# A change to a kernel

A Trainium2 kernel in raw Bass. Each change is traced through the code before it is run; then its result is given, and at the end why.

## The inputs

From the reference program:

~~~python
kernel_name = 'mk_conv_attn_hybrid_d4_conv_nhwc256_r4_d57b45'
~~~

The reference program's inputs, by name, type and shape:

~~~text
x: float32 [32, 16, 16, 64]
L0_conv_Wq: float32 [64, 64]
L0_conv_bq: float32 [64]
L0_conv_Wk: float32 [64, 64]
L0_conv_bk: float32 [64]
L0_conv_Wv: float32 [64, 64]
L0_conv_bv: float32 [64]
L0_conv_Wo: float32 [64, 64]
L0_conv_bo: float32 [64]
L0_conv_logit_scale: float32 [8, 1, 1]
L0_conv_cpb_w1: float32 [128, 2]
L0_conv_cpb_b1: float32 [128]
L0_conv_cpb_w2: float32 [8, 128]
L1_conv_Wr: float32 [64, 16]
L1_conv_br: float32 [16]
L1_conv_gamma: float32 [16]
L1_conv_beta: float32 [16]
L1_conv_mean: float32 [16]
L1_conv_var: float32 [16]
L1_conv_Ws: float32 [16, 144]
L1_conv_bs: float32 [144]
L1_conv_Wi: float32 [64, 64]
L1_conv_bi: float32 [64]
L2_attn_W_qkv: float32 [64, 192]
L2_attn_b_qkv: float32 [192]
L2_attn_W_out: float32 [64, 64]
L2_attn_b_out: float32 [64]
L2_ffn_Wr: float32 [64, 8]
L2_ffn_br: float32 [8]
L2_ffn_W1: float32 [8, 64, 128]
L2_ffn_b1: float32 [8, 128]
L2_ffn_W2: float32 [8, 128, 64]
L2_ffn_b2: float32 [8, 64]
L2_ffn_gamma: float32 [64]
L2_ffn_beta: float32 [64]
L3_attn_w_norm1: float32 [64]
L3_attn_w_qkv: float32 [64, 192]
L3_attn_w_out: float32 [64, 64]
L3_attn_b_out: float32 [64]
L3_attn_w_norm2: float32 [64]
L3_ffn_router_w: float32 [8, 64]
L3_ffn_w1: float32 [8, 682, 64]
L3_ffn_w2: float32 [8, 64, 682]
L3_ffn_w3: float32 [8, 682, 64]
~~~

## The kernel

This version passes the check below. Parts that the changes do not touch are left out, as marked.

~~~python
import concourse.bass as bass
from concourse import mybir
from contextlib import ExitStack
import numpy as np
F32, F16 = mybir.dt.float32, mybir.dt.float16
I32, U32 = mybir.dt.int32, mybir.dt.uint32
ALU = mybir.AluOpType
ACT = mybir.ActivationFunctionType
AX = mybir.AxisListType.X
B, HH, WW, C = 32, 16, 16, 64
HALF = B // 2
N = HH * WW
P = 2 * C
COLS = HALF * N
CHUNK = 512
NCH = COLS // CHUNK
# ... lines 17 to 19 left out
PAIRS = COLS // WT
# ... lines 21 to 24 left out
RR, KK, PH = 16, 9, HH + 2
E, FH = 8, 128
HB, NHB = 114, 6
# ... lines 28 to 34 stand in the diff
NT = (4 * COLS + E * (SLOTS - 1)) // SLOTS
CAP = 2 * COLS + SLOTS
EMPTY = 7
EARLY = 6
MATS = ["ident", "pair", "head", "wq0", "wk0", "wv0", "mean", "centre", "sum", "stack", "wo0",
         "wi1", "wr1", "wq2t", "wk2t", "wv2", "wo2",
# ... lines 41 to 47 stand in the diff
M = {n: i for i, n in enumerate(MATS)}
V = {n: i for i, n in enumerate(VECS)}
STEPS = {
# ... lines 51 to 83 left out
CHUNKS = {
# ... lines 85 to 89 left out
    "act_keys": ["k4_exp", "v4_kept", "q4_exp"],
    "act_mixed": ["z4_ln", "z4", "m4_sq", "m4_ln", "m4_rstd"],
    "act_routed": ["a5_sq", "a5_ln", "a5_rstd", "r5_exp", "xtok", "rows5_high"],
# ... lines 93 to 103 stand in the diff
        sems = {}
        def S(step):
            name = PLACE.get(step, (step, 0))[0]
            if name not in sems:
                sems[name] = nc.alloc_semaphore(name)
            return sems[name]
        def when(step, n):
            return S(step), PLACE.get(step, (step, 0))[1] + n
        def S4(op):
            return S(TURN[op][0])
        def chunk(op, c):
            name, i, n = TURN[op]
            return S(name), n * c + i + 1
# ... lines 117 to 123 stand in the diff
        big = sb("big", [P, 11136])
        KVS = sb("KVS", [P, HALF, 128])
        KSS = sb("KSS", [P, HALF, 128])
        l2w = sb("l2w", [P, E * NHB * C])
        up2 = l2w[:, 0:E * FH].bitcast(F16).rearrange("p (e v n) -> p e v n", e=E, v=2)
        down2 = l2w[:, E * FH:E * FH + 3 * E * C].bitcast(F16)
        expert2 = ctx.enter_context(nc.sbuf_tensor("expert2", [1, HALF], I32))
        index = ctx.enter_context(nc.sbuf_tensor("index", [P, 2, 2 * TILES], U32))
        ident16 = ctx.enter_context(nc.sbuf_tensor("ident16", [P, 136], F16))
        expert = ctx.enter_context(nc.sbuf_tensor("expert", [1, (NT + 1) // ROUND], I32))
        rows = sb("rows", [P, 2, 128])
        mats = sb("mats", [P, len(MATS), 128])
        vecs = sb("vecs", [P, len(VECS)])
        small = sb("small", [P, 1024])
        bank = [ctx.enter_context(nc.psum_tensor(f"bank{i}", [P, CHUNK], F32)) for i in range(NCH)]
        def mat(name):
            return mats[:, M[name], :]
        def vec(name, n=1):
            return vecs[:, V[name]:V[name] + n]
        def ch(t, c, p0=0, p1=P):
            return t[p0:p1, c * CHUNK:(c + 1) * CHUNK]
        VX = big[:, 0:PAIRS * HP * VW].rearrange("p (n w) -> p n w", w=VW)
        o = PAIRS * HP * VW
        BM16 = big[:, o:o + NWIN * 512].bitcast(F16).rearrange("p (w v n) -> p w v n", w=NWIN, v=2)
# ... lines 148 to 161 left out
        taps16 = big[:, o:o + KK * 64].bitcast(F16).rearrange("p (t n) -> p t n", t=KK)
        o += KK * 64
        wexp16 = big[:, o:o + KK * 64].bitcast(F16).rearrange("p (t n) -> p t n", t=KK)
        A16 = [t[:, :, :].rearrange("p b n -> p (b n)").bitcast(F16) for t in (KVS, KSS)]
        wv16 = l2w[:, 0:128].bitcast(F16).rearrange("p (v n) -> p v n", v=2)
        stage = sb("stage", [P, 4608])
# ... lines 168 to 238 left out
        def gn_scalar(act, t):
            act.wait_ge(*when(t + "_var", 1))
            nc.scalar.activation(gsd, gvar, ACT.Ln, bias=vec("eps5")).then_inc(S(t + "_sd"), 1)
# ... lines 242 to 266 left out
        def ln_scalar(act, t, eps):
            act.preload_act_table_set("natural_log_exp_and_others")
            def rstd(c):
                act.wait_ge(*when(t + "_var", c + 1))
                nc.scalar.activation(ch(T2, c), bank[4 + c % 3][:, :], ACT.Ln, bias=vec(eps)).then_inc(S(t + "_ln"), 1)
                act.wait_ge(*when(t + "_ln", c + 1))
                nc.scalar.activation(ch(T2, c), ch(T2, c), ACT.Exp, scale=-0.5).then_inc(S(t + "_rstd"), 1)
            for c in range(NCH):
                act.wait_ge(*when(t + "_cen", c + 1))
                nc.scalar.activation(ch(T2, c), bank[c % 4][:, :], ACT.Square).then_inc(S(t + "_sq"), 1)
# ... lines 277 to 279 left out
        def ln_vector(dve, t, dst):
            for c in range(NCH):
                dve.wait_ge(*when(t + "_rstd", c + 1))
                nc.vector.tensor_tensor(ch(dst, c), bank[c % 4][:, :], ch(T2, c), ALU.mult).then_inc(S(t), 1)
        def rms_scalar(act, t, src, ready, eps):
            for c in range(NCH):
                act.wait_ge(*when(ready, c + 1))
                nc.scalar.activation(ch(T2, c), ch(src, c), ACT.Square).then_inc(S(t + "_sq"), 1)
            for c in range(NCH):
                act.wait_ge(*when(t + "_ms", c + 1))
                nc.scalar.activation(ch(T2, c), bank[c][:, :], ACT.Ln, bias=vec(eps)).then_inc(S(t + "_ln"), 1)
                act.wait_ge(*when(t + "_ln", c + 1))
                nc.scalar.activation(ch(T2, c), ch(T2, c), ACT.Exp, scale=-0.5).then_inc(S(t + "_rstd"), 1)
# ... lines 293 to 345 left out
        route = sb("route", [HALF, 512])
# ... lines 347 to 353 left out
        half16 = KSS[:, 0, :].bitcast(F16).rearrange("p (h n) -> p h n", h=2)
        X16 = [T2[:, 2048 * v:2048 * v + 2048].bitcast(F16) for v in range(2)]
        XS2 = [T4[:, 2048 * h:2048 * h + 2048].bitcast(F16) for h in range(2)]
# ... lines 357 to 361 left out
        big16 = big[:, :].bitcast(F16)
        ups = big16[:, 0:E * 4 * HID3].rearrange("p (e v n) -> p e v n", e=E, v=4)
# ... lines 364 to 374 stand in the diff
        KVR = [KVSf[:, 256 * i:256 * i + 256].rearrange("p (b n) -> p b n", b=2) for i in range(2)]
        KSR = [KVSf[:, 512 + 256 * i:768 + 256 * i].rearrange("p (b n) -> p b n", b=2) for i in range(2)]
        VR = [KSSf[:, 128 + 528 * i:656 + 528 * i].rearrange("p (j n) -> p j n", n=132) for i in range(2)]
        before16, ones16 = (rows[:, i, 0:64].bitcast(F16) for i in range(2))
        gates5 = small[:, 0:128].rearrange("p (k n) -> p k n", k=2)
        lg5, e5, work5, one5a, one5b, prod5 = (small[:, 128 + 64 * i:192 + 64 * i].rearrange("p (n e) -> p n e", e=E)
                                               for i in range(6))
        max5, sum5s, best5, slot5 = (small[:, 512 + 8 * i:520 + 8 * i] for i in range(4))
        base5 = [small[:, 544 + 8 * i:552 + 8 * i] for i in range(2)]
        sel16 = small[:, 560:592].bitcast(F16)
        nt5, end5, end5b, delta5 = (small[:, 728 + 8 * i:736 + 8 * i] for i in range(4))
# ... lines 386 to 393 stand in the diff
        XT = [s16[:, o + SLOTS * i:o + SLOTS * (1 + i)] for i in range(2)]
        HI5 = [s16[0:HB, o + SLOTS * (2 + i):o + SLOTS * (3 + i)] for i in range(3)]
        LO5 = [s16[0:HB, o + SLOTS * (5 + i):o + SLOTS * (6 + i)] for i in range(3)]
        S5 = [T3[0:HB, SLOTS * i:SLOTS * i + SLOTS] for i in range(3)]
        H5 = [T3[0:HB, SLOTS * (3 + i):SLOTS * (4 + i)] for i in range(3)]
        Y5 = [stage[:, 2624 + 256 * i:2880 + 256 * i].rearrange("p (i c) -> p i c", c=C) for i in range(2)]
        HID = [stage[:, 256 * i:256 * i + 256] for i in range(4)]
        HID_HI = [stage[:, 1024 + 128 * i:1152 + 128 * i].bitcast(F16) for i in range(4)]
        HID_LO = [stage[:, 1536 + 128 * i:1664 + 128 * i].bitcast(F16) for i in range(4)]
        MIX = [stage[:, 2048 + 256 * i:2304 + 256 * i] for i in range(2)]
        CAPACITY = float(-(-B * N * 5 // 4 // E))
        block = ctx.enter_context(nc.Block())
        @block.sync
        def _(sp):
            sp.dma_start(T2[0:2, 0:TBL], feats_d).then_inc(S("loaded_feats"), 16)
            sp.dma_start(cw1, cw1_d).then_inc(S("loaded_feats"), 16)
            sp.dma_start(vecs[:, :], vecs_d).then_inc(S("loaded_vecs"), 16)
            sp.dma_start(mats[:, 0:EARLY, :], mats_d[:, 0:EARLY, :]).then_inc(S("loaded_early"), 16)
            for i in range(4):
                cut = slice(i * COLS // 4, (i + 1) * COLS // 4)
# ... lines 414 to 416 left out
            sp.dma_start(X[:, :], xi_d).then_inc(S("loaded_xi"), 16)
# ... lines 418 to 421 left out
            sp.dma_start(w1l2, w1l2_d).then_inc(S("loaded_l2"), 16)
            sp.dma_start(w2l2, w2l2_d).then_inc(S("loaded_l2"), 16)
# ... lines 424 to 426 left out
            for i in range(2 * E):
                if i >= 2:
                    sp.wait_ge(*when("ups_split", 2 * (i - 1)))
                sp.dma_start(WS5[i % 2], (w1l3_d, w3l3_d)[i % 2][:, i // 2, :]).then_inc(S(f"loaded_l3_{i % 2}"), 16)
            sp.wait_ge(*when("y3_kept", HALF))
            for e in range(E):
                i = 2 * E + e
# ... lines 434 to 449 stand in the diff
            sp.wait_ge(*when("tiles5", 1))
# ... lines 451 to 459 stand in the diff
            for b in range(1, NT // ROUND):
                for r in range(2):
                    load5(b * 2 + r, r)
# ... lines 463 to 480 stand in the diff
            pool.wait_ge(*when("ident16", 1))
            pool.wait_ge(*when("ident16_pad", 1))
# ... lines 483 to 490 left out
            for c in range(NCH):
                nc.gpsimd.tensor_copy(ch(A16[0], c), ch(A, c)).then_inc(S("a16_high"), 1)
                pool.wait_ge(*when("a16_high", c + 1))
                nc.gpsimd.tensor_tensor(ch(A16[1], c), ch(A, c), ch(A16[0], c), ALU.subtract) \
# ... lines 495 to 500 left out
            for w in range(NWIN):
                nc.gpsimd.tensor_tensor(ch(T4, w).rearrange("p (h k) -> p h k", h=HEADS),
                                        ch(T4, 7).rearrange("p (h k) -> p h k", h=HEADS),
                                        wmask[:, w, :].unsqueeze(1).broadcast_to([P, HEADS, WT]),
                                        ALU.add).then_inc(S("bm_split"), 1)
                pool.wait_ge(*when("bm_split", 3 * w + 1))
                nc.gpsimd.tensor_copy(BM16[:, w, 0, :], ch(T4, w)).then_inc(S("bm_split"), 1)
                pool.wait_ge(*when("bm_split", 3 * w + 2))
                nc.gpsimd.tensor_tensor(BM16[:, w, 1, :], ch(T4, w), BM16[:, w, 0, :], ALU.subtract) \
                    .then_inc(S("bm_split"), 1)
            def stage_keys(k, w):
# ... lines 512 to 517 left out
                nc.gpsimd.tensor_tensor(QB[s].rearrange("p (h q) -> p h q", h=2),
                                        T1[:, bass.ds(n * WT, WT)].unsqueeze(1).broadcast_to([P, 2, WT]),
                                        vec("half0", 2).unsqueeze(2).broadcast_to([P, 2, WT]),
                                        ALU.mult).then_inc(S("l0_staged"), 1)
                nc.gpsimd.tensor_tensor(KX[s].rearrange("p (h k) -> p h k", h=HEADS),
                                        T2[:, bass.ds(n * WT, WT)].unsqueeze(1).broadcast_to([P, HEADS, WT]),
                                        hmask.unsqueeze(2).broadcast_to([P, HEADS, WT]),
# ... lines 525 to 561 left out
                split5(i)
            for c in range(NCH):
                pool.wait_ge(*when("x16_high", c + 1))
# ... lines 565 to 589 stand in the diff
                send5(c, 1, 0)
                send5(c, 1, 1)
            def ids5(t):
                if t >= 4:
# ... lines 594 to 606 stand in the diff
                n = t * NHB + k
                pool.wait_ge(*when("high5", n + 1))
# ... lines 609 to 611 left out
            for t in range(NT + 1):
# ... lines 613 to 616 left out
                if t < NT:
                    low5_pool(t, 5)
                if t >= 1:
# ... lines 620 to 638 stand in the diff
            dve.wait_ge(*when("loaded_vecs", 16))
            nc.vector.tensor_tensor(hmask, mats[:, M["head"], 0:64:8], mats[:, M["head"], 64:128:8],
                                    ALU.add).then_inc(S("hmask"), 1)
            nc.vector.tensor_copy(ident16[:, 0:128], mat("ident")).then_inc(S("ident16"), 1)
            nc.vector.tensor_scalar(lsc, vec("ls0"), float(np.log(np.float32(100.0))), None, ALU.min) \
# ... lines 644 to 671 left out
            for i in range(2):
                rows_ = bank[2 + i][:, :].rearrange("p (k v h) -> p v h k", v=2, h=HEADS)
                to = ch(T4, 7).rearrange("p (h k) -> p h k", h=HEADS)[:, :, 32 * i:32 * i + 32]
# ... lines 675 to 677 left out
            for t, T in (("q", T1), ("k", T2)):
# ... lines 679 to 841 left out
            for c in range(NCH - 2, NCH):
                dve.wait_ge(*when("q2_rs", c + 1))
                nc.vector.tensor_tensor(ch(T2, c), ch(T2, c), ch(T1, c), ALU.mult).then_inc(S("q2_ready"), 1)
# ... lines 845 to 848 left out
            nc.vector.tensor_copy(half16, mats[:, M["half0"]:M["half0"] + 2, :]).then_inc(S("half16"), 1)
# ... lines 850 to 855 left out
            def link(instruction):
                links[0] += 1
                instruction.then_inc(S("link"), 1)
                dve.wait_ge(*when("link", links[0]))
# ... lines 860 to 898 left out
            for k, (one, g) in enumerate(((o13, s2a), (o23, s2b))):
                for h in range(2):
                    nc.vector.tensor_tensor(
                        odiag.rearrange("p (b h k e) -> p b h k e", h=2, k=2, e=E)[:, :, h, k, :],
                        eye.unsqueeze(2).broadcast_to([HALF, HALF, E]),
                        one[:, h, :].unsqueeze(1).broadcast_to([HALF, HALF, E]), ALU.mult).then_inc(S("r3_hot"), 1)
                nc.vector.tensor_tensor(kdiag.rearrange("p (b h k) -> p b h k", h=2, k=2)[:, :, :, k],
                                        eye.unsqueeze(2).broadcast_to([HALF, HALF, 2]),
                                        g.unsqueeze(1).broadcast_to([HALF, HALF, 2]), ALU.mult).then_inc(S("r3_hot"), 1)
# ... lines 908 to 941 left out
            for h in range(2):
                q = slice(64 * h, 64 * h + 64)
                nc.vector.tensor_tensor(tb[q], g4[q, :, h, :],
                                        vec("b2_0", E)[q, :].unsqueeze(1).broadcast_to([64, HALF, E]), ALU.mult) \
# ... lines 946 to 948 left out
            def mix3(b, p):
                dve.wait_ge(*when("down3", 4 * (b + 1)))
                at_ = bass.ds(b * N, N)
                for i in range(2):
                    nc.vector.scalar_tensor_tensor(MIX[p], bank[4 + p][:, i * N:(i + 1) * N],
                                                   gate2[:, bass.ds(b * 2 + i, 1)], MIX[p] if i else A[:, at_],
                                                   ALU.mult, ALU.add).then_inc(S("mix3"), 1)
                    dve.wait_ge(*when("mix3", 2 * b + i + 1))
                nc.vector.tensor_scalar(T1[:, at_], MIX[p], y2b[:, bass.ds(b, 1)], None, ALU.add) \
# ... lines 958 to 971 left out
            for c in range(NCH):
                dve.wait_ge(*when("l3_rstd", c + 1))
                nc.vector.tensor_tensor(ch(T3, c), bank[c % 4][:, :], ch(T2, c), ALU.mult).then_inc(S("l3"), 1)
                dve.wait_ge(*when("l3", c + 1))
                nc.vector.scalar_tensor_tensor(ch(X, c), ch(T3, c), vec("ga3"), ch(X, c), ALU.mult, ALU.add) \
                    .then_inc(S("x4_part"), 1)
                dve.wait_ge(*when("x4_part", c + 1))
                nc.vector.tensor_scalar(ch(X, c), ch(X, c), vec("be3"), None, ALU.add).then_inc(S("x4_ready"), 1)
            nc.vector.tensor_copy(before16, mat("before")).then_inc(S("counting"), 1)
            nc.vector.memset(ones16, 1.0).then_inc(S("counting"), 1)
            for i in range(2):
# ... lines 983 to 990 stand in the diff
            def n4_vector(c):
                dve.wait_ge(*chunk("n4_rstd", c))
                nc.vector.scalar_tensor_tensor(ch(T1, c), T2P[c], vec("n14"), ch(A, c), ALU.mult, ALU.mult) \
# ... lines 994 to 1010 left out
            def ks4_spread(c):
# ... lines 1012 to 1014 left out
                nc.vector.tensor_tensor(KSR[c % 2], sums4(c)[:, :, 128:129].broadcast_to([P, 2, 128]),
                                        mat("head").unsqueeze(1).broadcast_to([P, 2, 128]), ALU.mult) \
                    .then_inc(S4("ks4_kept"), 1)
            def kv4_masked(c):
                nc.vector.tensor_tensor(KVR[c % 2], sums4(c)[:, :, 0:128],
                                        mat("head").unsqueeze(1).broadcast_to([P, 2, 128]), ALU.mult) \
# ... lines 1021 to 1025 left out
            def h4_vector(c):
                dve.wait_ge(*chunk("o4_proj", c))
                nc.vector.scalar_tensor_tensor(ch(T4, c), bank[4][:, :], vec("bo4"), ch(A, c), ALU.add, ALU.add) \
                    .then_inc(S4("h4"), 1)
            def m4_vector(c):
# ... lines 1031 to 1033 left out
                nc.vector.tensor_tensor(ch(T4, c), ch(T4, c), T2P[c], ALU.mult).then_inc(S4("m4"), 1)
                dve.wait_ge(*chunk("m4", c))
                nc.vector.tensor_tensor(ch(X, c), ch(X, c), ch(T4, c), ALU.add).then_inc(S4("x5_ready"), 1)
            def a5_vector(c):
                dve.wait_ge(*chunk("a5_rstd", c))
                nc.vector.tensor_tensor(ch(A, c), bank[6][:, :], T2P[c], ALU.mult).then_inc(S4("a5"), 1)
# ... lines 1040 to 1042 left out
            def kept5(c):
                dve.wait_ge(*chunk("r5_logits", c))
                nc.vector.tensor_copy(lg5, bank[7][:, 0:64].rearrange("p (n e) -> p n e", e=E)) \
                    .then_inc(S4("r5_kept"), 1)
                dve.wait_ge(*chunk("r5_kept", c))
                link(nc.vector.tensor_reduce(max5, lg5, AX, ALU.max))
                nc.vector.tensor_tensor(e5, lg5, spread(max5), ALU.subtract).then_inc(S4("r5_in"), 1)
                dve.wait_ge(*chunk("r5_in", c))
            def first5(c):
                link(nc.vector.tensor_tensor(one5a, lg5, spread(max5), ALU.is_ge))
# ... lines 1053 to 1055 left out
            def second5(c):
                dve.wait_ge(*chunk("r5_exp", c))
                link(nc.vector.scalar_tensor_tensor(work5, one5a, -4.0, e5, ALU.mult, ALU.add))
                link(nc.vector.tensor_reduce(max5, work5, AX, ALU.max))
                link(nc.vector.tensor_tensor(one5b, work5, spread(max5), ALU.is_ge))
# ... lines 1061 to 1063 left out
                nc.vector.tensor_tensor(sel16.rearrange("p (n e) -> p n e", e=E), one5a, one5b, ALU.add) \
                    .then_inc(S4("sel5"), 1)
            def low5_rows(c):
                dve.wait_ge(*chunk("rows5_high", c))
                link(nc.vector.tensor_copy(dest5[:, 8 * c:8 * c + 8], dest5f[:, 8 * c:8 * c + 8]))
                r = rows5v[:, 8 * c:8 * c + 8]
                nc.vector.tensor_tensor(r[:, :, C:2 * C], bank[6][:, :].rearrange("p (n c) -> p n c", c=C),
                                        r[:, :, 0:C], ALU.subtract).then_inc(S4("rows5_low"), 1)
            def index5(c):
                old, new = base5[c % 2], base5[(c + 1) % 2]
                dve.wait_ge(*chunk("counted5", c))
                link(nc.vector.tensor_tensor(work5, bank[7][:, 0:64].rearrange("p (n e) -> p n e", e=E),
                                             old.unsqueeze(1).broadcast_to([P, 8, E]), ALU.add))
                nc.vector.tensor_tensor(new, old, bank[7][:, 64:64 + E], ALU.add).then_inc(S4("pos5"), 1)
                dve.wait_ge(*chunk("pos5", c))
                for k, one in enumerate((one5a, one5b)):
                    link(nc.vector.tensor_tensor(prod5, one, work5, ALU.mult))
# ... lines 1081 to 1083 left out
            def gates_of(c):
                ga, gb = (gates5[:, k, 8 * c:8 * c + 8] for k in range(2))
                link(nc.vector.tensor_reduce(sum5s, e5, AX, ALU.add))
                link(nc.vector.reciprocal(sum5s, sum5s))
                link(nc.vector.tensor_tensor(gb, max5, sum5s, ALU.mult))
                link(nc.vector.scalar_tensor_tensor(best5, gb, 1e-9, sum5s, ALU.add, ALU.add))
# ... lines 1090 to 1095 stand in the diff
                if within(k - 3):
                    a5_vector(k - 3)
                if within(k - 2):
# ... lines 1099 to 1114 left out
                if within(k - 1):
                    q4_negative(k - 1)
# ... lines 1117 to 1124 stand in the diff
                    kv4_masked(k - 1)
                if within(k):
                    n4_vector(k)
            total = base5[NCH % 2]
            nc.vector.tensor_copy(pads5, total[0:1, :]).then_inc(S("pads5"), 1)
            link(nc.vector.tensor_tensor(nt5, total, vec("cap0", E), ALU.subtract))
            link(nc.vector.tensor_scalar(nt5, nt5, 1.0 / SLOTS, (SLOTS - 1) / SLOTS - 0.5 + 0.5 / SLOTS,
# ... lines 1132 to 1140 left out
            link(nc.vector.tensor_scalar(delta5, nt5, -float(SLOTS), float(CAP), ALU.mult, ALU.add))
            tiles = mats[0:1, M["iota"], 0:2 * NB]
            link(nc.vector.tensor_tensor(cmp5, tiles.unsqueeze(2).broadcast_to([1, 2 * NB, E]),
                                         ends[0:1, :].unsqueeze(1).broadcast_to([1, 2 * NB, E]), ALU.is_ge))
            link(nc.vector.tensor_reduce(exp5, cmp5, AX, ALU.add))
            link(nc.vector.tensor_tensor(sum5t, cmp5, delta5[0:1, :].unsqueeze(1).broadcast_to([1, 2 * NB, E]), ALU.mult))
            link(nc.vector.tensor_reduce(rows5f, sum5t, AX, ALU.add))
            link(nc.vector.scalar_tensor_tensor(rows5f, tiles, float(SLOTS), rows5f, ALU.mult, ALU.add))
            nc.vector.tensor_copy(rows5t, rows5f).then_inc(S("tiles5"), 1)
            link(nc.vector.tensor_scalar(exp5, exp5, float(E - 1), None, ALU.min))
            digits = exp5.rearrange("p (b r) -> p b r", r=ROUND)
            link(nc.vector.tensor_copy(pack5, digits[:, :, ROUND - 1]))
            for r in range(ROUND - 2, -1, -1):
                link(nc.vector.scalar_tensor_tensor(pack5, pack5, float(E), digits[:, :, r], ALU.mult, ALU.add))
            link(nc.vector.tensor_scalar(pack5, pack5, float(E), None, ALU.mult))
# ... lines 1156 to 1173 left out
                nc.vector.tensor_tensor(LO5[q], H5[q], HI5[q], ALU.subtract).then_inc(S("low5"), 1)
            def sum5(t, s):
# ... lines 1176 to 1196 stand in the diff
            act.wait_ge(*when("loaded_vecs", 16))
            act.wait_ge(*when("bias_hid", 1))
# ... lines 1199 to 1205 left out
            for t, T in (("q", T1), ("k", T2)):
# ... lines 1207 to 1211 left out
                for c in range(NCH):
# ... lines 1213 to 1215 left out
                    nc.scalar.activation(ch(T3, c), ch(T3, c), ACT.Exp, scale=-0.5, bias=vec("ln10")) \
# ... lines 1217 to 1234 left out
            def add_bias(c):
                nc.scalar.activation(ch(X, c), ch(X, c), ACT.Identity, bias=wo_bias).then_inc(S("xi_biased"), 1)
# ... lines 1237 to 1250 left out
            nc.scalar.activation(bnv[:, 1:2], vec("va1"), ACT.Ln, bias=vec("eps3")).then_inc(S("bn_sd"), 1)
# ... lines 1252 to 1273 left out
            for c in range(NCH):
                act.wait_ge(*when("k2_ready", c + 1))
                nc.scalar.activation(ch(T2, c), ch(T1, c), ACT.Square).then_inc(S("k2_fourth"), 1)
# ... lines 1277 to 1279 left out
            nc.scalar.activation(krs, kln, ACT.Exp, scale=-0.5, bias=vec("ln16")).then_inc(S("k2_rs"), 1)
# ... lines 1281 to 1283 left out
            def q_rs(c):
                act.wait_ge(*when("q2_clip", c + 1))
                nc.scalar.activation(ch(T1, c), ch(T1, c), ACT.Ln, bias=vec("tiny")).then_inc(S("q2_ln"), 1)
# ... lines 1287 to 1289 left out
            for c in range(NCH):
                act.wait_ge(*when("q2_proj", c + 1))
                nc.scalar.activation(ch(T2, c), bank[c % 4][:, :], ACT.Square, bias=bqc).then_inc(S("q2_sq"), 1)
                act.wait_ge(*when("q2_sq", c + 1))
                nc.scalar.activation(ch(T4, c), ch(T2, c), ACT.Square).then_inc(S("q2_fourth"), 1)
                act.wait_ge(*when("q2_s1", c + 1))
                nc.scalar.activation(ch(T1, c), bank[c % 4][:, :], ACT.Square, scale=1e-12 * 2.0 ** 20,
                                     bias=vec("guard")).then_inc(S("q2_guard"), 1)
# ... lines 1298 to 1306 left out
            for c in range(NCH):
                nc.scalar.activation(ch(X16[0], c), ch(A, c), ACT.Copy).then_inc(S("x16_high"), 1)
# ... lines 1309 to 1366 left out
            def z4_scalar(c):
                act.wait_ge(*chunk("den4", c))
                nc.scalar.activation(ch(T3, c), bank[4][:, :], ACT.Ln, bias=vec("eps6")).then_inc(S4("z4_ln"), 1)
                act.wait_ge(*chunk("z4_ln", c))
                nc.scalar.activation(ch(T3, c), ch(T3, c), ACT.Exp, scale=-1.0).then_inc(S4("z4"), 1)
            def r5_exp(c):
                act.wait_ge(*chunk("r5_in", c))
                nc.scalar.activation(e5, e5, ACT.Exp).then_inc(S4("r5_exp"), 1)
            def x_kept(c):
                act.wait_ge(*chunk("x_turned", c))
                nc.scalar.activation(ch(T4, c), bank[7][:, :], ACT.Copy).then_inc(S4("xtok"), 1)
# ... lines 1378 to 1426 left out
            def result5(t, s, b):
                act.wait_ge(*when("down5", NHB * t + NHB))
                if later(t, 2):
                    act.wait_ge(*when(f"resulted_{s}", 16 * SUB * b))
                y = bank[6 + s][:, :].rearrange("p (i v c) -> p i v c", v=2, c=C)
                nc.scalar.activation(Y5[s], y[:, :, 0, :], ACT.Copy).then_inc(S("y5_high"), 1)
# ... lines 1433 to 1456 left out
        def _(pe):
            pe.wait_ge(*when("loaded_vecs", 16))
            pe.wait_ge(*when("loaded_feats", 32))
            nc.tensor.matmul(bank[1][:, 0:TBL], cw1, T2[0:2, 0:TBL], start=True, stop=True).then_inc(S("bias_hid"), 1)
# ... lines 1461 to 1676 left out
            nc.tensor.matmul(bank[1][0:HALF, 0:16], vec("one")[0:HALF, :].broadcast_to([HALF, HALF]), lc,
                             start=True, stop=True).then_inc(S("r3_load"), 1)
# ... lines 1679 to 1693 left out
            nc.tensor.matmul(bank[6][:, 0:256], vec("one")[0:HALF, :].broadcast_to([HALF, 128]), gdiag,
                             start=True, stop=True).then_inc(S("r3_gates"), 1)
# ... lines 1696 to 1743 left out
            def a4_centre(c):
# ... lines 1745 to 1748 left out
                nc.tensor.matmul(bank[0][:, :], mat("centre"), ch(X, c), start=True, stop=True).then_inc(S4("a4_cen"), 1)
# ... lines 1750 to 1799 left out
            def a5_centre(c):
                pe.wait_ge(*chunk("x5_ready", c))
                if c:
                    pe.wait_ge(*chunk("rows5_low", c - 1))
                nc.tensor.matmul(bank[6][:, :], mat("centre"), ch(X, c), start=True, stop=True).then_inc(S4("a5_cen"), 1)
            def a5_variance(c):
                if c:
                    pe.wait_ge(*chunk("pos5", c - 1))
                mean4("a5_var", "a5_sq", c, bank[7][:, :])
            def logits5(c):
                pe.wait_ge(*chunk("a5", c))
# ... lines 1811 to 1819 left out
            def x_turned(c):
                pe.wait_ge(*chunk("r5_kept", c))
# ... lines 1822 to 1824 left out
            def counted5(c):
                pe.wait_ge(*chunk("sel5", c))
                pe.wait_ge(*chunk("xtok", c))
# ... lines 1828 to 1874 left out
            def turn5(b, s):
                t = 2 * b + s
                pe.wait_ge(*when(f"loaded_xs_{s}", 16 * (b + 1)))
                if later(t, 2):
                    pe.wait_ge(*when("y5", t - 1))
# ... lines 1880 to 1935 left out
def constants():
# ... lines 1937 to 1942 left out
    par = (np.arange(32) // 8) % 2
    stack[:64, 64:96] = par == 0
    stack[64:, 64:96] = par == 1
    mats = {"ident": eye, "mean": same / 64, "centre": eye - same / 64, "pair": pair, "head": head,
            "sum": same, "stack": stack, "before": np.triu(np.ones((128, 128), np.float32), 1),
            "half0": np.kron([[1, 1], [0, 0]], np.eye(64)).astype(np.float32),
            "half1": np.kron([[0, 0], [1, 1]], np.eye(64)).astype(np.float32),
            "iota": np.tile(np.arange(128, dtype=np.float32), (128, 1))}
    ws = WS
    r = np.arange(-(ws - 1), ws, dtype=np.float32)
    tbl = np.stack(np.meshgrid(r, r, indexing="ij"), axis=-1)
# ... lines 1954 to 1960 left out
    for hs in (slice(0, -ws), slice(-ws, -SS), slice(-SS, None)):
        for wsl in (slice(0, -ws), slice(-ws, -SS), slice(-SS, None)):
# ... lines 1963 to 1968 left out
    m = np.arange(KK * C)
    for h in range(2):
        taps[64 * h + m % C, m // C, 64 * h + m // KK] = 1
    widx = (m // KK // 4) * KK + m % KK
    return mats, feats, wmask, taps, widx
# ... lines 1974 to 1980 stand in the diff
    w = {k: np.asarray(v) for k, v in w.items()}
    x = np.asarray(x)
    mats, feats, wmask, taps, widx = constants()
    rolled = np.roll(x, (-SS, -SS), axis=(1, 2)).reshape(B, 2, WS, 2, WS, C).transpose(0, 1, 3, 2, 4, 5)
    arr = {"xw": halves(rolled.reshape(B, N, C)), "xi": halves(x.reshape(B, N, C))}
    hp, par, d = np.meshgrid(np.arange(HP), np.arange(2), np.arange(DH), indexing="ij")
# ... lines 1987 to 2015 left out
    vecs = {"row0": 64 * np.arange(128), "nlow1": nlow, "bq0": two(w["L0_conv_bq"]), "bk0": two(w["L0_conv_bk"]), "bv0": bv0, "bo0": two(w["L0_conv_bo"]),
# ... lines 2017 to 2023 left out
            "eps6": np.full(128, 1e-6), "eps5": np.full(128, 1e-5), "eps3": np.full(128, 1e-3),
            "tiny": np.full(128, 2.0 ** -60), "ln10": np.full(128, 10 * np.log(2)), "ln20": np.full(128, 20 * np.log(2)),
# ... lines 2026 to 2035 stand in the diff
        vecs[f"rank{e}"] = np.full(128, E - e)
        for h in range(2):
            vecs[f"brr{h * E + e}"] = np.broadcast_to(w["L2_ffn_br"][e], (128,))
    arr["vecs"] = np.ascontiguousarray(np.stack([np.asarray(vecs[n], np.float32) for n in VECS], 1))
# ... lines 2040 to 2060 left out
    nc = _bacc.Bacc("TRN2", target_bir_lowering=False, num_devices=1)
    args, arrays = [], {}
    for name in _INS:
# ... lines 2064 to 2073 stand in the diff
~~~

## The check

Each version is built for the chip and then run in the instruction-level simulator with its race detector on. The run must end, and the outputs must be finite and agree with the reference within bounds. A version can fail by a data race, a semaphore race, a deadlock, NaN or inf, wrong values, a read of memory that it has not written, or a refusal by the build. The simulator fills memory that was never written with NaN and refuses most reads of bytes that still belong to an earlier tile.

## Change 1, to the kernel above

~~~diff
--- before.py
+++ after.py
@@ -28,7 +28,8 @@
 TILES = COLS // 128
 HID3 = HB * NHB
 TBL = 240
-RW = 2 * C + 2
+RW = 2 * C + 4
+GATE = C + 1
 SLOTS = 512
 SUB = SLOTS // 128
 ROUND = 2
@@ -41,7 +42,7 @@
         "wq4", "wk4", "wv4", "wo4", "rt3", "rt5", "before", "iota", "half0", "half1"]
 VECS = (["bq0", "bk0", "bv0", "bo0", "ls0", "bi1", "br1", "ga1", "be1", "mu1", "va1",
          "nlow1", "bq2", "bk2", "bv2", "bo2", "ga3", "be3", "n14", "bo4", "n24", "cb1",
-         "eps6", "eps5", "eps3", "tiny", "ln10", "ln20", "ln16", "guard", "one", "par0", "par1", "half0", "half1", "row0"] + [f"dump{m}" for m in range(8 * SUB)] + [f"cap{e}" for e in range(E)]
+         "eps6", "eps5", "eps3", "tiny", "ln10", "ln20", "ln16", "guard", "one", "par0", "par1", "half0", "half1", "row0"] + [f"dump{m}" for m in range(SUB)] + [f"cap{e}" for e in range(E)]
         + [f"w2c{h}" for h in range(HEADS)] + [f"b1_{e}" for e in range(E)]
         + [f"b2_{e}" for e in range(E)] + [f"brr{k}" for k in range(2 * E)]
         + [f"rank{e}" for e in range(E)])
@@ -93,11 +94,11 @@
     "dve_normed": ["a4", "n4"],
     "dve_keys": ["k4_neg", "k4_elu", "q4_neg", "ks4_kept", "q4_elu", "kv4_kept"],
     "dve_mixed": ["o4", "h4", "m4_gain", "m4", "x5_ready"],
-    "dve_routed": ["a5", "r5_kept", "r5_in", "sel5", "rows5_low", "pos5", "index5_0", "index5_1"],
+    "dve_routed": ["a5", "r5_kept", "r5_in", "sel5", "rows5_low", "gate5", "pos5", "index5_0", "index5_1"],
 }
 TURN = {op: (name, i, len(ops)) for name, ops in CHUNKS.items() for i, op in enumerate(ops)}
 def network(nc, xw_d, xi_d, mats_d, vecs_d, feats_d, cw1_d, wmask_d, taps_d, wexp_d,
-            w1l2_d, w2l2_d, w1l3_d, w3l3_d, w2l3_d, out_d, slots_d, results_d):
+            w1l2_d, w2l2_d, w1l3_d, w3l3_d, w2l3_d, out_d, slots_d):
     with ExitStack() as ctx:
         def sb(name, shape):
             return ctx.enter_context(nc.sbuf_tensor(name, shape, F32))
@@ -117,7 +118,7 @@
         X = sb("X", [P, COLS])
         A = sb("A", [P, COLS])
         T1 = sb("T1", [P, COLS])
-        T2X = sb("T2", [P, COLS + TILES * 2])
+        T2X = sb("T2", [P, COLS + TILES * 4])
         T2 = T2X[:, 0:COLS]
         T34 = sb("T34", [P, 2 * COLS])
         T3, T4 = T34[:, 0:COLS], T34[:, COLS:2 * COLS]
@@ -364,11 +365,14 @@
         downs = l2w[:, :].bitcast(F16)[0:HB, 0:E * NHB * 2 * C].rearrange("p (n) -> p n")
         w2v = downs.rearrange("p (e k v c) -> p e k v c", e=E, k=NHB, v=2)
         WS5 = [stage[:, HID3 * i:HID3 * i + HID3] for i in range(2)]
-        zeros5 = stage[:, 4608 - 8 * SUB * (RW // 2):4608]
+        zeros5 = stage[:, 4608 - SUB * (RW // 2):4608]
+        zeros_out = stage[:, 3840:3840 + SUB * C]
+        out_rows = out_d.rearrange("q (n c) -> (q n) c", c=C)
         rows5 = T2X[:, :].bitcast(F16)
+        rows5u = T2X[:, :].bitcast(U32)
         rows5v = rows5.rearrange("p (n v) -> p n v", v=RW)
         dest5 = T2X[:, :].bitcast(U32).rearrange("p (n v) -> p n v", v=RW // 2)[:, :, C]
-        later5 = small[:, 600:664].bitcast(U32)
+        gate5 = T2X[:, :].rearrange("p (n v) -> p n v", v=RW // 2)[:, :, GATE]
         dest5f = small[:, 664:728]
         T2P = [T2X[:, RW * 4 * c:RW * 4 * c + CHUNK] for c in range(NCH)]
         KVSf, KSSf = (t[:, :, :].rearrange("p b n -> p (b n)") for t in (KVS, KSS))
@@ -386,8 +390,7 @@
         rows5t = small[0:1, 880:880 + NT + 1].bitcast(I32)
         pads5 = small[0:1, 928:928 + E].bitcast(I32)
         IDS = [small[:, 856 + SUB * i:856 + SUB * i + SUB].bitcast(U32) for i in range(4)]
-        G5 = [t.rearrange("p (n c) -> p n c", c=C) for t in (A[:, :], X[:, :])]
-        xtokn = T4.rearrange("p (n c) -> p n c", c=C)
+        GATES = [small[:, 936 + SUB * i:936 + SUB * i + SUB] for i in range(4)]
         s16 = stage[:, :].bitcast(F16)
         XS = [s16[:, SUB * RW * i:SUB * RW * (i + 1)].rearrange("p (i v) -> p i v", v=RW) for i in range(2)]
         o = 2 * SUB * RW
@@ -434,16 +437,22 @@
                 sp.wait_ge(*when("ups_split", 2 * (i - 1)))
                 sp.dma_start(WS5[i % 2][0:HB, 0:NHB * C], w2l3_d[:, e, :, :].rearrange("p k c -> p (k c)")) \
                     .then_inc(S(f"loaded_l3_{i % 2}"), 16)
-            sp.wait_ge(*when("zeros5", 2))
-            empty = zeros5.bitcast(F16).rearrange("p (e v) -> p e v", e=E)
-            sp.dma_start(slots_d[E * CAP:E * CAP + EMPTY * SLOTS, :].rearrange("(t p i) v -> p t (i v)", p=P, i=SUB),
-                         empty[:, 0:EMPTY, :]).then_inc(S("slots_empty"), 16)
+            sp.wait_ge(*when("zeros5", 3))
+            empty = zeros5.bitcast(U32)
+            for i in range(EMPTY):
+                sp.dma_start(slots_d[E * CAP + i * SLOTS:E * CAP + (i + 1) * SLOTS, :]
+                             .rearrange("(p i) v -> p (i v)", i=SUB), empty).then_inc(S("slots_empty"), 16)
+            sp.dma_start(out_rows[2 * P * TILES:2 * P * TILES + SLOTS, :].rearrange("(p i) c -> p (i c)", i=SUB),
+                         zeros_out).then_inc(S("stored"), 16)
+            for c in range(NCH):
+                sp.wait_ge(*chunk("xtok", c))
+                sp.dma_start(out_d[0:P, c * CHUNK:(c + 1) * CHUNK], ch(T4, c)).then_inc(S("stored"), 16)
             sp.wait_ge(*when("pads5", 1))
             for e in range(E):
                 row = sp.value_load(pads5[0:1, e:e + 1], min_val=e * CAP, max_val=e * CAP + 2 * COLS)
                 sp.dma_start(slots_d[bass.ds(row, SLOTS), :].rearrange("(p i) v -> p (i v)", i=SUB),
-                             empty[:, e, :]).then_inc(S("slots_empty"), 16)
-            sp.wait_ge(*when("slots_empty", 16 * (E + 1)))
+                             empty).then_inc(S("slots_empty"), 16)
+            sp.wait_ge(*when("slots_empty", 16 * (E + EMPTY)))
             for k in range(2):
                 for q in range(2):
                     sp.wait_ge(*when(f"sent_{k}_{q}", 16 * 4 * NCH))
@@ -451,9 +460,9 @@
             def load5(t, s):
                 if later(t, 2):
                     sp.wait_ge(*when("turned5", t - 1))
-                    sp.wait_ge(*when("ids5", t - 1))
+                    sp.wait_ge(*when("ids5", 2 * (t - 1)))
                 row = sp.value_load(rows5t[0:1, bass.ds(t, 1)], min_val=0, max_val=E * CAP + (EMPTY - 1) * SLOTS)
-                sp.dma_start(XS[s], slots_d[bass.ds(row, SLOTS), :].rearrange("(p i) v -> p i v", i=SUB)) \
+                sp.dma_start(XS[s].bitcast(U32), slots_d[bass.ds(row, SLOTS), :].rearrange("(p i) v -> p i v", i=SUB)) \
                     .then_inc(S(f"loaded_xs_{s}"), 16)
             for t in range(2):
                 load5(t, t)
@@ -463,18 +472,6 @@
             load5(NT - 1, 0)
             for s in range(2):
                 sp.wait_ge(*when(f"resulted_{s}", 16 * SUB * ((NT + 1 - s) // 2)))
-            back = results_d[0:2 * P * 2 * TILES, :].rearrange("(k p n) c -> k p n c", k=2, p=P)
-            for i in range(4):
-                ns = slice(16 * i, 16 * i + 16)
-                for k in range(2):
-                    sp.dma_start(G5[k][:, ns, :], back[k][:, ns, :]).then_inc(S(f"back_{i}"), 16)
-            for c in range(NCH):
-                if c in (1, 3, 5):
-                    sp.wait_ge(*when("mixed5_pool", c // 2 + 1))
-                else:
-                    sp.wait_ge(*when("mixed5", {0: 1, 2: 2, 4: 3, 6: 4, 7: 5}[c]))
-                sp.dma_start(out_d[:, c * CHUNK:(c + 1) * CHUNK], ch(T4, c)).then_inc(S("stored"), 16)
-            sp.wait_ge(*when("stored", 16 * NCH))
         @block.gpsimd
         def _(pool):
             nc.gpsimd.memset(ident16[:, 128:136], 0.0).then_inc(S("ident16_pad"), 1)
@@ -565,25 +562,26 @@
                 nc.gpsimd.tensor_tensor(ch(X16[1], c), ch(A, c), ch(X16[0], c), ALU.subtract) \
                     .then_inc(S("x16_low"), 1)
             pool.wait_ge(*when("y3_kept", HALF))
+            nc.gpsimd.memset(zeros_out, 0.0).then_inc(S("zeros5"), 1)
             nc.gpsimd.memset(zeros5, 0.0).then_inc(S("zeros5"), 1)
-            pool.wait_ge(*when("zeros5", 1))
+            pool.wait_ge(*when("zeros5", 2))
             nc.gpsimd.tensor_copy(zeros5.bitcast(U32).rearrange("p (m v) -> p m v", v=RW // 2)[:, :, C],
-                                  vec("dump0", 8 * SUB)).then_inc(S("zeros5"), 1)
+                                  vec("dump0", SUB)).then_inc(S("zeros5"), 1)
             for i in range(2 * E, 3 * E):
                 split5(i)
             def send5(c, k, q):
                 if k == 1:
                     ns = slice(8 * c + 4 * q, 8 * c + 4 * q + 4)
                     pool.wait_ge(*when(f"sent_0_{q}", 16 * 4 * (c + 1)))
-                    nc.gpsimd.tensor_copy(dest5[:, ns], later5[:, ns]).then_inc(S("dest5_later"), 1)
-                    pool.wait_ge(*when("dest5_later", 2 * c + q + 1))
+                    nc.gpsimd.tensor_copy(gate5[:, ns], gates5[:, 1, ns]).then_inc(S("gate5_later"), 1)
+                    pool.wait_ge(*when("gate5_later", 2 * c + q + 1))
                 for n in range(8 * c + 4 * q, 8 * c + 4 * q + 4):
                     pool.indirect_dma_start(
                         slots_d, bass.IndirectOffsetOnAxis(ap=index[:, k, n:n + 1], axis=0),
-                        rows5[:, n * RW:(n + 1) * RW], None).then_inc(S(f"sent_{k}_{q}"), 16)
-            pool.wait_ge(*when("dest5", 2))
+                        rows5u[:, n * (RW // 2):(n + 1) * (RW // 2)], None).then_inc(S(f"sent_{k}_{q}"), 16)
             for c in range(NCH):
                 pool.wait_ge(*chunk("rows5_low", c))
+                pool.wait_ge(*chunk("gate5", c))
                 pool.wait_ge(*chunk("index5_1", c))
                 send5(c, 0, 0)
                 send5(c, 0, 1)
@@ -594,13 +592,18 @@
                     pool.wait_ge(*when(f"resulted_{t % 2}", 16 * SUB * (t // 2 - 1)))
                 pool.wait_ge(*when(f"loaded_xs_{t % 2}", 16 * (t // 2 + 1)))
                 nc.gpsimd.tensor_copy(IDS[t % 4], XS[t % 2].bitcast(U32)[:, :, C]).then_inc(S("ids5"), 1)
+                nc.gpsimd.tensor_copy(GATES[t % 4], XS[t % 2].bitcast(F32)[:, :, GATE]).then_inc(S("ids5"), 1)
             def results5(t, subs):
-                pool.wait_ge(*when("y5", t + 1))
-                pool.wait_ge(*when("ids5", t + 1))
+                pool.wait_ge(*when("gated5", t + 1))
+                pool.wait_ge(*when("ids5", 2 * (t + 1)))
+                if t >= 1:
+                    pool.wait_ge(*when(f"resulted_{(t - 1) % 2}", 16 * SUB * ((t - 1) // 2 + 1)))
+                else:
+                    pool.wait_ge(*when("stored", 16 * (NCH + 1)))
                 for i in subs:
                     pool.indirect_dma_start(
-                        results_d, bass.IndirectOffsetOnAxis(ap=IDS[t % 4][:, i:i + 1], axis=0),
-                        Y5[t % 2][:, i, :], None).then_inc(S(f"resulted_{t % 2}"), 16)
+                        out_rows, bass.IndirectOffsetOnAxis(ap=IDS[t % 4][:, i:i + 1], axis=0),
+                        Y5[t % 2][:, i, :], None, compute_op=ALU.add).then_inc(S(f"resulted_{t % 2}"), 16)
             ids5(0)
             ids5(1)
             def low5_pool(t, k):
@@ -620,19 +623,6 @@
                     results5(t - 1, (2, 3))
                     if t + 1 < NT:
                         ids5(t + 1)
-            for c in (1, 3, 5):
-                pool.wait_ge(*when(f"back_{c // 2}", 32))
-                ns = slice(8 * c, 8 * c + 8)
-                for k in range(2):
-                    g = G5[k][:, ns, :]
-                    nc.gpsimd.tensor_tensor(g, g, gates5[:, k, ns].unsqueeze(2).broadcast_to([P, 8, C]), ALU.mult) \
-                        .then_inc(S("mix5_pool"), 1)
-                pool.wait_ge(*when("mix5_pool", 3 * (c // 2) + 2))
-                nc.gpsimd.tensor_tensor(G5[0][:, ns, :], G5[0][:, ns, :], G5[1][:, ns, :], ALU.add) \
-                    .then_inc(S("mix5_pool"), 1)
-                pool.wait_ge(*when("mix5_pool", 3 * (c // 2) + 3))
-                nc.gpsimd.tensor_tensor(xtokn[:, ns, :], xtokn[:, ns, :], G5[0][:, ns, :], ALU.add) \
-                    .then_inc(S("mixed5_pool"), 1)
         @block.vector
         def _(dve):
             dve.wait_ge(*when("loaded_early", 16))
@@ -983,8 +973,7 @@
                 nc.vector.memset(VR[i][:, :, 128:129], 1.0).then_inc(S("counting"), 1)
             link(nc.vector.tensor_copy(base5[0], vec("cap0", E)))
             link(nc.vector.tensor_scalar(dest5f, mats[:, M["iota"], 0:64], vec("row0"), None, ALU.add))
-            nc.vector.tensor_scalar(later5, dest5f, float(2 * P * TILES), None, ALU.add).then_inc(S("dest5"), 1)
-            nc.vector.tensor_copy(max5, base5[0]).then_inc(S("dest5"), 1)
+            link(nc.vector.tensor_copy(max5, base5[0]))
             def a4_vector(c):
                 dve.wait_ge(*chunk("a4_rstd", c))
                 nc.vector.tensor_tensor(ch(A, c), bank[0][:, :], T2P[c], ALU.mult).then_inc(S4("a4"), 1)
@@ -1090,6 +1079,7 @@
                 link(nc.vector.reciprocal(best5, best5))
                 link(nc.vector.tensor_tensor(ga, sum5s, best5, ALU.mult))
                 link(nc.vector.tensor_tensor(gb, gb, best5, ALU.mult))
+                nc.vector.tensor_copy(gate5[:, 8 * c:8 * c + 8], ga).then_inc(S4("gate5"), 1)
             def within(c):
                 return 0 <= c < NCH
             for k in range(NCH + 3):
@@ -1117,8 +1107,8 @@
                 if within(k - 2):
                     m4_vector(k - 2)
                 if within(k - 3):
+                    gates_of(k - 3)
                     index5(k - 3)
-                    gates_of(k - 3)
                 if within(k - 1):
                     ks4_spread(k - 1)
                     q4_elu(k - 1)
@@ -1176,21 +1166,12 @@
                 dve.wait_ge(*when("y5_high", t + 1))
                 y = bank[6 + s][:, :].rearrange("p (i v c) -> p i v c", v=2, c=C)
                 nc.vector.tensor_tensor(Y5[s], Y5[s], y[:, :, 1, :], ALU.add).then_inc(S("y5"), 1)
+                dve.wait_ge(*when("y5", t + 1))
+                dve.wait_ge(*when("ids5", 2 * (t + 1)))
+                nc.vector.tensor_tensor(Y5[s], Y5[s], GATES[t % 4].unsqueeze(2).broadcast_to([P, SUB, C]), ALU.mult) \
+                    .then_inc(S("gated5"), 1)
             steps3(dve, tile_vector)
             sum5(NT - 1, (NT - 1) % 2)
-            for i, c in enumerate((0, 2, 4, 6, 7)):
-                dve.wait_ge(*when(f"back_{c // 2}", 32))
-                ns = slice(8 * c, 8 * c + 8)
-                for k in range(2):
-                    g = G5[k][:, ns, :]
-                    nc.vector.tensor_tensor(g, g, gates5[:, k, ns].unsqueeze(2).broadcast_to([P, 8, C]), ALU.mult) \
-                        .then_inc(S("mix5"), 1)
-                dve.wait_ge(*when("mix5", 3 * i + 2))
-                nc.vector.tensor_tensor(G5[0][:, ns, :], G5[0][:, ns, :], G5[1][:, ns, :], ALU.add) \
-                    .then_inc(S("mix5"), 1)
-                dve.wait_ge(*when("mix5", 3 * i + 3))
-                nc.vector.tensor_tensor(xtokn[:, ns, :], xtokn[:, ns, :], G5[0][:, ns, :], ALU.add) \
-                    .then_inc(S("mixed5"), 1)
         @block.scalar
         def _(act):
             act.preload_act_table_set("natural_log_exp_and_others")
@@ -1974,7 +1955,8 @@
 def halves(x):
     return np.ascontiguousarray(x.reshape(2, HALF, N, C).transpose(0, 3, 1, 2).reshape(P, COLS))
 _INS = ["xw", "xi", "mats", "vecs", "feats", "cw1", "wmask", "taps", "wexp", "w1l2", "w2l2", "w1l3", "w3l3", "w2l3"]
-OUTPUT_NAMES = [("out_0", (P, COLS))]
+OUT_ROWS = P + SLOTS * C // COLS
+OUTPUT_NAMES = [("out_0", (OUT_ROWS, COLS))]
 def kernel(x, **w):
     import concourse.bacc as _bacc
     from concourse.bass_utils import run_bass_kernel_spmd as _run
@@ -2026,10 +2008,10 @@
             "ln16": np.full(128, 20 * np.log(2) - np.log(16)), "guard": np.full(128, 1e-19 * 2.0 ** 20),
             "one": np.ones(128), "par0": np.arange(128) < 64, "par1": np.arange(128) >= 64,
             "half0": np.arange(128) < 64, "half1": np.arange(128) >= 64}
+    for m in range(SUB):
+        vecs[f"dump{m}"] = 2 * P * TILES + SUB * np.arange(128) + m
     for e in range(E):
         vecs[f"w2c{e}"] = w["L0_conv_cpb_w2"][e]
-        for m in range(SUB):
-            vecs[f"dump{e * SUB + m}"] = 2 * P * 2 * TILES + e * SLOTS + SUB * np.arange(128) + m
         vecs[f"cap{e}"] = np.full(128, e * CAP)
         vecs[f"b1_{e}"] = w["L2_ffn_b1"][e]
         vecs[f"b2_{e}"] = two(w["L2_ffn_b2"][e])
@@ -2064,10 +2046,9 @@
         a = arr[name]
         arrays[f"in_{name}"] = a
         args.append(nc.dram_tensor(f"in_{name}", a.shape, F32, kind="ExternalInput").ap())
-    args.append(nc.dram_tensor("out_0", (P, COLS), F32, kind="ExternalOutput").ap())
-    args.append(nc.dram_tensor("slots", (E * CAP + EMPTY * SLOTS, RW), F16, kind="Internal").ap())
-    args.append(nc.dram_tensor("results", (2 * P * 2 * TILES + 8 * SLOTS, C), F32, kind="Internal").ap())
+    args.append(nc.dram_tensor("out_0", (OUT_ROWS, COLS), F32, kind="ExternalOutput").ap())
+    args.append(nc.dram_tensor("slots", (E * CAP + EMPTY * SLOTS, RW // 2), U32, kind="Internal").ap())
     network(nc, *args)
     r = _run(nc, [arrays], core_ids=[0])
-    y = np.asarray(r.results[0]["out_0"])
+    y = np.asarray(r.results[0]["out_0"])[0:P]
     return y.reshape(128, TILES, 2, C).transpose(2, 1, 0, 3).reshape(B, HH, WW, C)
~~~

### Trace

1. Inventory.
- RW goes from 130 to 132 f16, and GATE = 65.
- dump vecs drop from 32 to 4.
- "gate5" joins `dve_routed`; `results_d` goes.
- T2X grows by 64 words.
- `zeros5` shrinks; `zeros_out`, `out_rows`, `rows5u`, `gate5` and GATES appear; `later5`, G5 and `xtokn` go.
- sp: new empties, `stored` DMAs, `load5` counts, and the tail is removed.
- pool: three-step `zeros5`, `gate5_later`, two `ids5` increments per tile, accumulating `results5`, and mixing removed.
- dve: `dest5` sem gone, `gate5` write, `gates_of` before `index5`, `gated5`, and mixing removed.
- Host: OUT_ROWS, dump values, U32 slots, output slice.

2. Shapes. COLS = 4096, TILES = 32, so 64 rows per partition. 64*66 = 4224 = 4096+128, which is T2X exactly. T2P[c] starts at 528c; c=7 covers 3696..4208, inside. Row n holds f16 data in words 0..63, dest at 64 and gate at 65. Chunk c's rows occupy 528c..528c+527, so T2P[c] and the rows of another chunk never meet.

3. Space. Bytes per partition:
- X, A, T1 49152; T2X 16896; T34 32768; big 44544: 143360.
- KVS and KSS 16384; l2w 12288: 172032.
- expert2 64, index 512, ident16 272, expert 80, rows 1024: 173984.
- mats 27*512 = 13824; vecs 96*4 = 384: 188192.
- small 4096, stage 18432, route 2048: 212768.
The Trainium skill (SBUF size) gives about 208 KiB usable, 212992. This fits, by a small margin. The net growth is only 256-112 = 144. Any allocation in left-out lines is unseen, so this stays a small risk.

4. Stage. XS takes 2*264 = 528 words. o = 1056 f16; LO5 ends at 1056+4096 = 5152 f16 = word 2576, below Y5 at 2624. Y5 ends at 3136. `zeros_out` is 3840..4096 and `zeros5` is 4344..4608. Both lie inside the old `zeros5` (2528..4608), written after the same `y3_kept` wait, and no printed tile buffer overlaps them.

5. small. NT = 20472//512 = 39; rows5t is 880..920, pads5 928..936, GATES 936..952, IDS 856..872. No printed view uses 936..952. Left-out views cannot be checked.

6. `zeros5` semaphore. Pool memsets give 1 and 2, `wait_ge(zeros5, 2)`, then the dump copy gives 3, which sp waits for. The dump column is word 64 of each 66, and word 65 stays 0. If "zeros5", "ids5" or "stored" have fixed counts in the left-out STEPS, the offsets could shift; that is not shown.

7. Empties. Seven DMAs of [128,264] U32 into 512x66 rows, then eight at pads5. The wait is 16*15 and the increments are 15*16. The highest pad end is e*CAP+8192+512 = (e+1)*CAP, in bounds. Pads start at the expert's count, so they miss the sent rows.

8. Does the semaphore `dve_routed` still count in program order? n is now 9. In iteration k the printed `if within(k - 3)` runs `gates_of` (gate5), then `index5` (pos5, index5_0, index5_1), matching "gate5","pos5",... . The call of `low5_rows` is in left-out lines; it had to precede pos5 before, and both moved calls remain after it. `gates_of` reads e5 and max5, finished by `second5`; the printed part of `index5` writes work5, prod5 and base5. Reordering does not change an input. Links order every RAW step up to ga and gb.

9. Does writing `gate5` clobber a live T2P[c]? `a5_vector(k - 3)` read it earlier on the same engine and in the same iteration, and links complete in between. `rows5_high` writes data words only. No overlap.

10. Sends. Pool waits for rows5_low, gate5 and index5_1. For k=1 it waits `sent_0_q` at 64(c+1), so the four DMAs that read old gates are done; then it copies gates5[:,1], waits `gate5_later` 2c+q+1 (c=0: 1,2; c=3: 7,8; c=7: 15,16), and sends. gb was completed by its link before the gate5 increment. dest5 stays the same for both experts, as accumulation requires. The removed `dest5` wait guarded later5 only; dest5f is ordered by its link.

11. Destination rows. dest = 64p+n, and `out_rows` merges q and n with 4096/64 = 64 per q, so the row is 64q+n. T4 chunk c holds tokens p, n=8c..8c+7, stored at columns 512c. This agrees. OUT_ROWS = 136 gives 8704 rows; dumps are 8192..8703. The host slices [0:P].

12. Initial contents. sp zeroes rows 8192..8703 and copies eight T4 chunks after `xtok` c: 9*16 = 144. Pool's first `results5(0)` waits for `stored` 16*(8+1) = 144, the full count. Every row an accumulate reads has been written. Printed later buffers S5 and H5 sit in T3, so T4 is not overwritten. The xtok waits need only the L4/L5 pipeline, and sp gives that nothing after its weight loads; no cycle.

13. Accumulates. The Trainium skill (DMA rules) warns that indices must be unique in one DMA, and that accumulates on the same bytes must wait for each other. Across tiles: t=1 waits `resulted_0` 64; t=2 waits `resulted_1` 64; t=20 waits `resulted_1` 64*10; t=38 waits `resulted_1` 64*19. Each is every sub of tile t-1. Within a tile four DMAs fly together: one expert per tile names a token once, and its pad rows are part of one contiguous 512-row pattern with distinct dumps. An empty block has 512 distinct dumps. So no duplicates. Accumulation issued from GpSimd is the legal engine, f32 to f32.

14. Tile loads. `load5(t)` waits `ids5` 2(t-1): for t=2, 2 increments, both copies of tile 0; t=38 waits 74. U32 views are [P,4,66] on both sides. `ids5(4)` waits `resulted_0` 64; that implies gated5 of tile 0, so GATES[0] and IDS[0] are free.

15. Gating. DVE waits y5 t+1 and ids5 2(t+1), multiplies Y5 by GATES broadcast over 64, and increments gated5; pool waits gated5 t+1. ACT rewrites Y5[s] only after `resulted_s` 64b. `GATES[t % 4]` needs an integer t in `sum5`; `steps3` is left out, while the sp and pool tile loops are plain `range`. If ids5 waited on gated5 of the same tile there would be a cycle; it waits only for loads and tile t-4.

16. Ending. sp waits resulted_0 64*20 and resulted_1 64*19, the totals of 20 even and 19 odd tiles. Output stores were awaited by pool earlier. Pads give gate 0 times a finite y, harmless.

17. Weighing. No fault found in the printed lines. The riskiest access is the accumulate into `out_rows`, closed by the `resulted_{(t - 1) % 2}` wait and the 144 on `stored`. Remaining doubts are the small SBUF margin, left-out STEPS counts and small views, and the type of t in `sum5`. The forecast is that the version passes.

Verdict before the run: it passes the check (chance of passing: 82 in 100).

### Result

The version passed the check. It also gave the right result on a Trainium2 chip.

## Why change 1 passed

A near version produced NaN or inf:

~~~text
NonfiniteError: T2 has 3 nan elements, 0.01775568181818182%
~~~

From that version to this one:

~~~diff
--- before.py
+++ after.py
@@ -370,4 +370,5 @@
         out_rows = out_d.rearrange("q (n c) -> (q n) c", c=C)
         rows5 = T2X[:, :].bitcast(F16)
+        rows5u = T2X[:, :].bitcast(U32)
         rows5v = rows5.rearrange("p (n v) -> p n v", v=RW)
         dest5 = T2X[:, :].bitcast(U32).rearrange("p (n v) -> p n v", v=RW // 2)[:, :, C]
@@ -438,5 +439,5 @@
                     .then_inc(S(f"loaded_l3_{i % 2}"), 16)
             sp.wait_ge(*when("zeros5", 3))
-            empty = zeros5.bitcast(F16)
+            empty = zeros5.bitcast(U32)
             for i in range(EMPTY):
                 sp.dma_start(slots_d[E * CAP + i * SLOTS:E * CAP + (i + 1) * SLOTS, :]
@@ -462,5 +463,5 @@
                     sp.wait_ge(*when("ids5", 2 * (t - 1)))
                 row = sp.value_load(rows5t[0:1, bass.ds(t, 1)], min_val=0, max_val=E * CAP + (EMPTY - 1) * SLOTS)
-                sp.dma_start(XS[s], slots_d[bass.ds(row, SLOTS), :].rearrange("(p i) v -> p i v", i=SUB)) \
+                sp.dma_start(XS[s].bitcast(U32), slots_d[bass.ds(row, SLOTS), :].rearrange("(p i) v -> p i v", i=SUB)) \
                     .then_inc(S(f"loaded_xs_{s}"), 16)
             for t in range(2):
@@ -578,5 +579,5 @@
                     pool.indirect_dma_start(
                         slots_d, bass.IndirectOffsetOnAxis(ap=index[:, k, n:n + 1], axis=0),
-                        rows5[:, n * RW:(n + 1) * RW], None).then_inc(S(f"sent_{k}_{q}"), 16)
+                        rows5u[:, n * (RW // 2):(n + 1) * (RW // 2)], None).then_inc(S(f"sent_{k}_{q}"), 16)
             for c in range(NCH):
                 pool.wait_ge(*chunk("rows5_low", c))
@@ -2047,5 +2048,5 @@
         args.append(nc.dram_tensor(f"in_{name}", a.shape, F32, kind="ExternalInput").ap())
     args.append(nc.dram_tensor("out_0", (OUT_ROWS, COLS), F32, kind="ExternalOutput").ap())
-    args.append(nc.dram_tensor("slots", (E * CAP + EMPTY * SLOTS, RW), F16, kind="Internal").ap())
+    args.append(nc.dram_tensor("slots", (E * CAP + EMPTY * SLOTS, RW // 2), U32, kind="Internal").ap())
     network(nc, *args)
     r = _run(nc, [arrays], core_ids=[0])
~~~

The easiest place to break was the float bit pattern that now travels inside an F16 row. The copy to `gate5` puts an fp32 gate in word 65 of each 66-word row. Read as F16, that word is two halves, and a half whose exponent bits are all ones with a nonzero mantissa is a NaN, though the gate is finite.

The near version sent `rows5[:, n * RW:(n + 1) * RW]`, 128 × 132 = 16896 F16 elements. The message's 0.017756% is 3/16896, so the tensor "T2" fits one such send. The message names no instruction, but of the transfers that the repair changed only this send reads T2: the empties and `XS` lie in `stage`. The low half of a gate has nearly arbitrary bits, and about 1 in 32 gives an all-ones exponent, about 4 of 128 gates, close to 3.

This version sends `rows5u[:, n * (RW // 2):(n + 1) * (RW // 2)]`, declares `slots` as U32 and loads with `XS[s].bitcast(U32)`, so no transfer of a row interprets its bits as floats.

The deciding rule, that a float-typed operand is tested for NaN, comes from the message. The earlier passing kernel also moved F16 rows, but its extra word was only an integer of at most 16384 + 4095 = 20479, below 31744 (0x7C00), so no half was a NaN. The bytes moved are the same either way; the near version on a chip was not run.

The trace in hindsight. The forecast was right. The steps that carried it are 12 and 13, on the initial contents of `out_rows` and the ordering of the accumulates. The real trap was not asked about: step 14 notes only "U32 views are [P,4,66] on both sides", and step 10 follows the sends without their dtype. The result settles the doubts on the small SBUF margin in step 3, the left-out small views in step 5, the STEPS counts in step 6 and the type of t in step 15. Step 8 rested partly on the left-out call of `low5_rows`.

To carry over. When a change packs an fp32 value into a row viewed as F16, check the dtype of every DMA operand that carries the row: this simulator reports halves that look like NaN, while an integer view carries the same bytes without the NaN test.
